# A change to a kernel

A Trainium2 kernel in raw Bass. Each change is traced through the code before it is run; then its result is given, and at the end why.

## The inputs

From the reference program:

~~~python
kernel_name = 'mk_vit_tower_cls_d1_tok_img768_r4_33856c'
~~~

The reference program's inputs, by name, type and shape:

~~~text
x: float32 [64, 224, 224, 3]
cls_tok: float32 [1, 1, 192]
L0_tok_W: float32 [3840, 192]
L0_tok_b: float32 [192]
L0_attn_ww1: float32 [2304, 192]
L0_attn_ww2: float32 [192, 768]
L0_attn_bb2: float32 [192]
L0_attn_sx1: float32 []
L0_attn_zx1: float32 []
L0_attn_sw1: float32 []
L0_attn_zw1: float32 []
L0_attn_sq: float32 []
L0_attn_zq: float32 []
L0_attn_sk: float32 []
L0_attn_zk: float32 []
L0_attn_sa: float32 []
L0_attn_za: float32 []
L0_attn_sv: float32 []
L0_attn_zv: float32 []
L0_attn_sx2: float32 []
L0_attn_zx2: float32 []
L0_attn_sw2: float32 []
L0_attn_zw2: float32 []
L0_ffn_w_in: float32 [1024, 192]
L0_ffn_g_in: float32 [192]
L0_ffn_w_out: float32 [192, 512]
L0_ffn_g_out: float32 [512]
~~~

## The kernel

This version passes the check below. Parts that the changes do not touch are left out, as marked.

~~~python
import concourse.bass as bass
from concourse import mybir
from contextlib import ExitStack
def vit_tower_kernel(nc, xt, w_tok, tok_b, cls_tok, w1t, w2t, bb2, quant, w_in_t, g_in, w_out_t, g_out,
                     h_res, x_int, z_row, out):
    fp32, bf16, i16, i32 = mybir.dt.float32, mybir.dt.bfloat16, mybir.dt.int16, mybir.dt.int32
    ALU = mybir.AluOpType
    ACT = mybir.ActivationFunctionType
    AX = mybir.AxisListType
    B, N, D = out.shape
    HEADS, DH = 12, 64
    INNER = HEADS * DH
    KH = D // 2
    TOK = [(0, 128), (128, N - 128)]
    R1 = N - 128
    GRID = 14
    KC = 6
    HB = B // 2
    HID = g_out.shape[0]
    PACK = 6
# ... lines 21 to 23 left out
    with ctx:
        def sb(name, shape, dt):
            return ctx.enter_context(nc.sbuf_tensor(name, shape, dt))
        def sem(name):
            return ctx.enter_context(nc.semaphore(name))
        def wait(eng, s, value):
            if isinstance(value, int) and value <= 0:
                return
            eng.wait_ge(s, value)
        def wait_apart(eng, s, value):
            wait(eng, s, value)
            if not isinstance(value, int):
                eng.sem_inc(s_apart[eng.engine], 1)
        psum = ctx.enter_context(nc.psum_tensor("psum", [128, 8, 512], fp32))
# ... lines 38 to 54 left out
        NR, NF, ND = KC * 5 * D, 4 * KC * D, 4 * D
        NX, NH = PACK * KC * 128, 2 * PACK * D
# ... lines 57 to 60 left out
        big = sb("big", [128, o_st + 3 * INNER], fp32)
        wraw = big[:, 0:NR].rearrange("p (a b c) -> p a b c", a=KC, b=5)
        weff = big[:, NR:NR + NF].rearrange("p (a b c) -> p a b c", a=4, b=KC)
        wmix = big[:, NR + NF:NR + NF + ND].rearrange("p (a b c) -> p a b c", a=2, b=2)
        xring = big[:, o_x:o_h].rearrange("p (a b) -> p a b", a=PACK)
        hb, hp = [big[:, o_h + k * NH:o_h + (k + 1) * NH].rearrange("p (a b c) -> p a b c", a=2, b=PACK)
# ... lines 67 to 71 left out
        rs = sb("rs", [128, 2, PACK], fp32)
        xi = big[:, o_xi:o_xb].bitcast(i16).rearrange("p (a b) -> p a b", a=PACK)
        xb = big[:, o_xb:o_st].bitcast(bf16).rearrange("p (a b c) -> p a b c", a=2, b=PACK)
# ... lines 75 to 77 left out
        w2b = sb("w2b", [128, KC, D], bf16)
        winb = sb("winb", [KH, 2, 2 * HID], bf16)
        woutb = sb("woutb", [128, 4, D], bf16)
        wsum = sb("wsum", [128, 2], fp32)
        wdeq = sb("wdeq", [128, 2], fp32)
        wsc = sb("wsc", [128, 2], fp32)
        NT16 = (N + 15) // 16 * 16
        xT = sb("xT", [128, 2, 2, 2, NT16], bf16)
        qki = sb("qki", [128, 6, 2, N], i16)
        qkb = sb("qkb", [128, 2, 12, 2, N + 1], bf16)
        vi = sb("vi", [128, 2, 2, INNER], i16)
        vb = sb("vb", [128, 3, 2, INNER], bf16)
        HN, NZ = HEADS * N, 224
        ex = big[:, 0:6 * HN].rearrange("p (i t h n) -> p i t h n", i=3, t=2, h=HEADS)
        zb = big[:, 6 * HN:8 * HN].rearrange("p (i h n) -> p i h n", i=2, h=HEADS)
        o_pt, n_pt = 8 * HN, 2 * HEADS * (N + 1)
# ... lines 94 to 98 left out
        pi = sb("pi", [128, 2, HEADS, N + 1], i16)
        oi = sb("oi", [128, 2, 6, N], i16)
        ob = sb("ob", [128, 6, N + 1], bf16)
        att = sb("att", [128, 2, 2, D], fp32)
# ... lines 103 to 109 stand in the diff
        s_weff0 = sem("weff_step")
        s_weffe = sem("weff_edge_step")
        s_stage_in = sem("stage_loaded")
        s_stage_free = sem("stage_used")
        s_wsum = sem("wsum_ready")
        s_wmean = sem("wmean_summed")
        s_x = [sem(f"x_loaded_{s}") for s in range(PACK)]
        s_emb = sem("embedding_summed")
        s_h = sem("h_ready")
        s_st = sem("stats_ready")
        s_mv = sem("mean_var_ready")
        s_ve = sem("var_eps_ready")
        s_rstd = sem("rstd_ready")
        s_rs = sem("rstd_over_s_ready")
# ... lines 124 to 130 stand in the diff
        evac = {k: sem(f"{k}_read") for k in ("qk", "v", "o", "y")}
        s_qkb = sem("qk_quantised")
        s_vb = sem("v_quantised")
        s_scores = sem("scores_summed")
# ... lines 135 to 146 left out
        s_t = {k: sem("ffn_" + k) for k in (
            "stats", "mean_var", "zc", "amax", "vareps", "x_rms", "step", "factors", "dequant", "xi",
# ... lines 149 to 153 left out
        s_wq = sem("weights_quantised")
        s_wdeq4 = sem("weight_scales_laid_out")
        s_wz = sem("w1_lower_rows_zeroed")
        s_wsc = sem("ternary_scale_step")
        s_t3o = [sem(f"ffn_stored_{p}") for p in range(2)]
        block = ctx.enter_context(nc.Block())
        INSIDE, TOP, BOTTOM, LEFT, RIGHT = 4, 1, 7, 3, 5
        CORNERS = [(0, 2), (6, 8)]
# ... lines 162 to 168 stand in the diff
        def weight_of(cls, chunk):
            quadrants = [(2 * chunk + half) // 3 for half in range(2)]
            hy, hxs = quadrants[0] // 2, [q % 2 for q in quadrants]
            row, col = cls // 3, cls % 3
            by_row = int((row == 0 and hy == 0) or (row == 2 and hy == 1))
            if col == 2 and chunk in MIXED:
                return wmix[:, MIXED.index(chunk), by_row, :]
            by_col = int((col == 0 and 0 in hxs) or (col == 2 and 1 in hxs))
            return weff[:, 2 * by_row + by_col, chunk, :]
        def folds():
            for c in range(KC):
                halves = [(2 * c + half) // 3 for half in range(2)]
                parts = [(0, 128)] if c not in MIXED else [(0, 64), (64, 128)]
                for (p0, p1), quadrant in zip(parts, halves):
                    hy, hx = quadrant // 2, quadrant % 2
                    by_none, by_col, by_row = [wraw[p0:p1, c, 1 + y + 2 * x, :]
                                               for y, x in ((hy, hx), (hy, 1 - hx), (1 - hy, hx))]
                    w = [weff[p0:p1, k, c, :] for k in range(4)]
                    mix = [wmix[p0:p1, MIXED.index(c), k, :] for k in range(2)] if c in MIXED else None
# ... lines 188 to 193 left out
                    yield both, wraw[p0:p1, c, 0, :], by_none
                    yield w[2], both, by_col
                    yield col, both, by_row
                    for dst, src in same:
                        yield dst, src, None
        FOLDS = len(list(folds()))
# ... lines 200 to 234 left out
        x_rows = x_int[0:B * N, :].rearrange("(b n) d -> b n d", b=B)
# ... lines 236 to 251 left out
        wdeq4 = sb("wdeq4", [128, 2, 2], fp32)
        MS, RMS, MAX, T_, A127, INV, S_, F_ = range(8)
        def val(which, par, k, rows, n=None):
            return pt[0:rows, (par, 1 - par)[which], k, which, 0:n]
        def pair_of(t):
            def pair(lag):
                if not isinstance(t, int):
# ... lines 259 to 271 left out
        def pair_rows(dram, j, rows, n):
            return dram[bass.ds(j * 256, rows * n), :].rearrange("(a p) d -> p a d", p=rows)
        def loads_of(j, par):
            return 16 * ((j - par) // 2 + 1) if isinstance(j, int) else 8 * (j - par) + 16
        def over_images(eng, step):
            for b in range(-2, B + 4):
                step(b, b % 2, b % 3)
        def dst_rows(dram, y, x, half, along_x):
            t0 = 1 + y * GRID + x
            img = dram[half * HB:(half + 1) * HB, :, :]
# ... lines 282 to 290 stand in the diff
            sp.dma_start(clsb[:, :], cls_tok.partition_broadcast(B)).then_inc(s_bias, 16)
            sp.wait_ge(s_stepp, 4)
            sp.dma_start(x_int[B * N:B * N + 16, :], vi[0:16, 0, 0, 0:XW].bitcast(bf16)).then_inc(s_xpad, 16)
            def load_pack(i, last=False):
                for s in range(2 if last else PACK):
# ... lines 296 to 314 stand in the diff
                if has_unit(b, -U1):
                    wait_apart(sp, s_zinv, b)
                    wait_apart(sp, s_zb, 48 * (b - 1))
                    for g in range(3):
                        sp.dma_start(z_row[g, :, :], zinv[g:128:32, 0:N]).then_inc(s_zrow, 16)
                    wait_apart(sp, s_zrow, 48 * b)
                    wait_apart(sp, s_pi, 2 * b - 4)
                    for g in range(3):
                        sp.dma_start(zb[:, 1 - par, 4 * g:4 * g + 4, :].rearrange("p h n -> p (h n)"),
                                     z_row[g, :, :].rearrange("h n -> (h n)").partition_broadcast(128))\
                          .then_inc(s_zb, 16)
            for image in range(2):
                load_xT(image)
            over_images(sp, image_step)
            for p in range(2):
                sp.wait_ge(s_added[p], 32 * (B // 2))
            def pair_step(t, par):
                if at := pair_of(t)(0):
                    r, n = at
                    wait_apart(sp, s_t["zc"], t - 1)
                    sp.dma_start(tin[0:r, par, 0:n, :], pair_rows(h_att, t, r, n)).then_inc(s_t3[par], 16)
            over_pairs(sp, pair_step)
            for p in range(2):
# ... lines 338 to 379 stand in the diff
                kind, k, d = PIECES[n]
                if not exists(b, d):
                    return
                im, bank = b + d, bank_of(b, n)
                ip = im % 2
                act.wait_ge(full[kind], PER[kind] * im + k + 1)
                if kind == "qk":
                    if k == 0:
                        wait(act, s_qkb, b + 2)
                    act.activation(qki[:, k, :, :], psum[:, bank, 0:2 * N]
# ... lines 390 to 392 left out
                elif kind == "v":
                    t, half = k // 2, k % 2
                    r, W = TOK[t][1], INNER // 2
                    if k == 0:
                        wait(act, s_vb, im - 1)
                    act.activation(vi[0:r, ip, t, half * W:(half + 1) * W], psum[0:r, bank, 0:W], ACT.Copy,
                                   scale=factor[F_V]).then_inc(evac[kind], 1)
                elif kind == "y":
                    if im > 1:
                        wait(act, s_added[ip], added(im, ip))
                    act.activation(att[:, ip, :, :], psum[:, bank, 0:2 * D].rearrange("p (t d) -> p t d", t=2),
                                   ACT.Copy, scale=factor[F_Y]).then_inc(evac[kind], 1)
                else:
                    if k == 0:
                        wait(act, s_ob, im - 1)
                    act.activation(oi[:, ip, 2 * k:2 * k + 2, :], psum[:, bank, 0:2 * N]
# ... lines 409 to 415 left out
            def image_step(b, par, tri):
                n = 0
                for u in range(U1):
                    U = U1 * b + u
                    if exists(b, 0):
                        g, t, r = u // 2, u % 2, TOK[u % 2][1]
                        act.wait_ge(s_scores, U + 1)
                        wait(act, s_pi, 2 * b - 5 + t)
                        act.activation(ex[0:r, tri, t, 4 * g:4 * g + 4, :].rearrange("p (a h) n -> p a h n", a=2),
                                       psum[0:r, 2 * t:2 * t + 2, 0:2 * N]
                                       .rearrange("p a (h n) -> p a h n", h=2), ACT.Exp,
                                       scale=factor[F_EXP]).then_inc(s_exp, 1)
# ... lines 428 to 433 stand in the diff
                if at := pair(2):
                    r, n = at
                    act.wait_ge(s_t["xT_summed"], t - 1)
                    act.activation(zT3[:, par, 0:n, :, 0:r], psum[0:KH, 4, :].bitcast(i16)[:, 0:512]
                                   .rearrange("p (a c n) -> p a c n", a=2, c=2)[:, 0:n, :, 0:r], ACT.Copy)\
                       .then_inc(s_t["xT_read"], 1)
                if at := pair(5):
                    r, n = at
                    act.wait_ge(s_t["yT_summed"], t - 4)
                    act.activation(yT3[:, 0:n, :, 0:r], psum[:, 5, :].bitcast(i16)
                                   .rearrange("p (a c n) -> p a c n", a=2, c=4)[:, 0:n, :, 0:r], ACT.Copy)\
                       .then_inc(s_t["yT_read"], 1)
                if at := pair(3):
                    r, n = at
                    for a in range(n):
                        act.wait_ge(s_t["hid"], 2 * (t - 3) + a + 1)
                        act.wait_ge(s_t["dequant"], t - 2)
                        wait(act, s_t["y"], 2 * (t - 4) + a + 1)
                        act.activation(silu[0:r, a, :], psum[0:r, 2 * a + 1, :], ACT.Silu,
                                       scale=pt[0:r, oth, F_, 0, a:a + 1]).then_inc(s_t["silu"], 1)
                if at := pair(4):
                    r, n = at
                    act.wait_ge(s_t["factors"], t)
                    wait(act, s_t["yT_summed"], t - 5)
# ... lines 458 to 461 left out
                if at := pair(1):
                    r, n = at
                    act.wait_ge(s_t["factors"], t)
                    wait(act, s_t["xT_summed"], t - 2)
# ... lines 466 to 469 left out
                if at := pair(3):
                    r, n = at
                    for a in range(n):
                        act.wait_ge(s_t["y"], 2 * (t - 3) + a + 1)
                        if a == 0:
                            wait(act, s_t["yms"], t - 4)
                            wait(act, s_t["square"], t - 3)
# ... lines 477 to 487 left out
                if pair(4) or pair(6):
                    wait(act, s_t["o_ready"], min(t - 5, NPAIR) if isinstance(t, int) else t - 5)
# ... lines 490 to 495 left out
            for p in range(2):
                act.wait_ge(s_added[p], 32 * (B // 2))
            over_pairs(act, pair_step)
        @block.gpsimd
        def _(pool):
            nc.gpsimd.memset(ident[:, :], 0.0).then_inc(s_stepp, 1)
            nc.gpsimd.memset(ones[:, :], 1.0).then_inc(s_stepp, 1)
            nc.gpsimd.memset(neg_half[:, :], -0.5).then_inc(s_stepp, 1)
            nc.gpsimd.memset(vi[:, :, :, :], 0.0).then_inc(s_stepp, 1)
# ... lines 505 to 514 stand in the diff
                pool.wait_ge(s_weffe, count + 1)
            pool.wait_ge(s_bias, 80)
            pool.wait_ge(s_step, CONST_STEPS)
            def pack_factors(i, par, k, s0, s1, r):
                wait_apart(pool, s_mv, k + 1)
                nc.gpsimd.tensor_scalar(ve[0:r, s0:s1], mv[0:r, par, s0:s1, 1], LN_EPS, None, ALU.add)\
                    .then_inc(s_ve, 1)
                wait_apart(pool, s_ve, k + 1)
                nc.gpsimd.tensor_tensor(rstd[0:r, s0:s1], ve[0:r, s0:s1], neg_half[0:r, s0:s1], ALU.pow)\
                    .then_inc(s_rstd, 1)
                wait_apart(pool, s_rstd, k + 1)
# ... lines 526 to 532 stand in the diff
            for i in range(2):
                pack_factors(i, i, i, 0, PACK, 128)
            with pool.Fori(0, LAST // 2 - 1) as i:
                for par in range(2):
                    pack_factors(2 * i + 2 + par, par, 2 * i + 2 + par, 0, PACK, 128)
# ... lines 538 to 543 stand in the diff
                        pool.dma_start(h_res[bass.ds(b - 4, 1), t0:t0 + r, :].rearrange("a n d -> (a n) d"),
                                       att[0:r, par, t, :], accum_op=ALU.add).then_inc(s_added[par], 16)
            over_images(pool, image_step)
            def pair_step(t, par):
                pair, oth, g = pair_of(t), 1 - par, nc.gpsimd
                if at := pair(4):
# ... lines 550 to 552 left out
                    g.tensor_scalar(val(1, par, MS, r, n), val(1, par, T_, r, n), 1.0 / HID, RMS_EPS,
                                    ALU.mult, ALU.add).then_inc(s_t["yms"], 1)
# ... lines 555 to 557 left out
                if at := pair(0):
# ... lines 559 to 561 left out
                    g.tensor_scalar(val(0, par, MS, r, n), mv3[0:r, par, 0:n, 1], 1.0 + RMS_EPS,
                                    LN_EPS * RMS_EPS, ALU.mult, ALU.add).then_inc(s_t["vareps"], 1)
# ... lines 564 to 566 left out
                if at := pair(3):
                    r, n = at
                    for a in range(n):
                        pool.wait_ge(s_t["y"], 2 * (t - 3) + a + 1)
                        if a == 0:
                            wait(pool, s_t["yi"], t - 4)
                        g.tensor_tensor(yg[0:r, oth, a, :], yy[0:r, a, :], goutb[0:r, :], ALU.mult)\
                            .then_inc(s_t["yg"], 1)
            over_pairs(pool, pair_step)
# ... lines 576 to 586 stand in the diff
                ins.then_inc(s_step, 1)
                n[0] += 1
                dve.wait_ge(s_step, n[0])
            const(v.reciprocal(inv[:, :], sc[:, :]))
            const(v.tensor_copy(zi[:, :], sc[:, :]))
            const(v.tensor_copy(zr[:, :], zi[:, :]))
            const(v.tensor_scalar(lo[:, :], zr[:, :], -1.0, None, ALU.mult))
            const(v.tensor_scalar(hi[:, :], zr[:, :], -1.0, 15.0, ALU.mult, ALU.add))
            def col(t, k):
                return t[:, k:k + 1]
            const(v.tensor_tensor(col(prod, 0), col(sc, SX1), col(sc, SW1), ALU.mult))
            const(v.tensor_tensor(col(fac, F_Q), col(prod, 0), col(inv, SQ), ALU.mult))
            const(v.tensor_tensor(col(fac, F_K), col(prod, 0), col(inv, SK), ALU.mult))
            const(v.tensor_tensor(col(fac, F_V), col(prod, 0), col(inv, SV), ALU.mult))
            const(v.tensor_tensor(col(prod, 1), col(sc, SQ), col(sc, SK), ALU.mult))
            const(v.tensor_scalar(col(fac, F_EXP), col(prod, 1), float(DH) ** -0.5, None, ALU.mult))
            const(v.tensor_tensor(col(prod, 2), col(sc, SA), col(sc, SV), ALU.mult))
            const(v.tensor_tensor(col(fac, F_O), col(prod, 2), col(inv, SX2), ALU.mult))
            const(v.tensor_tensor(col(fac, F_Y), col(sc, SX2), col(sc, SW2), ALU.mult))
# ... lines 606 to 609 left out
            const(v.memset(qkb[:, :, :, :, N:N + 1], 0.0))
            const(v.memset(ob[:, :, N:N + 1], 0.0))
# ... lines 612 to 616 left out
            def clip(dst, src, s, r, which):
                return v.tensor_scalar(dst, src, lo[0:r, which:which + 1], hi[0:r, which:which + 1],
                                       ALU.max, ALU.min)
            def slot_stats(k, s, par, r, tile=None):
                if tile is None:
                    v.tensor_copy(hb[0:r, par, s, :], clsb[0:r, :]).then_inc(s_h, 1)
                else:
                    dve.wait_ge(s_emb, tile + 1)
                    v.tensor_tensor(hb[0:r, par, s, :], psum[0:r, s, 0:D], tokb[0:r, :], ALU.add).then_inc(s_h, 1)
                dve.wait_ge(s_h, k + 1)
                v.bn_stats(st[0:r, s, :], hb[0:r, par, s, :]).then_inc(s_st, 1)
            def quantise(i, par, k, s0, s1, r):
                dve.wait_ge(s_rs, k + 1)
                for s in range(s0, s1):
                    ins = v.tensor_scalar(xi[0:r, s, :], hb[0:r, par, s, :], mv[0:r, par, s, 0:1],
                                          rs[0:r, par, s:s + 1], ALU.subtract, ALU.mult)
# ... lines 633 to 639 stand in the diff
                if not isinstance(i, int) or i > 1:
                    dve.wait_ge(s_hp, i - 1)
                for s in range(PACK):
                    slot_stats(PACK * i + s, s, par, 128, PACK * i + s)
                wait_apart(dve, s_st, PACK * (i + 1))
                for s in range(PACK):
                    ins = v.bn_aggr(mv[:, par, s, :], st[:, s, :])
                ins.then_inc(s_mv, 1)
                if not isinstance(i, int) or i > 0:
                    quantise(i - 1, 1 - par, i - 1, 0, PACK, 128)
# ... lines 650 to 654 left out
            def quantise_weight(n, rows, cols, dst, scale, low, high):
                v.tensor_scalar(stage_i[0:rows, 0:cols], stage[0:rows, 0:cols], scale, None, ALU.mult)\
                    .then_inc(s_stage_free, 1)
                dve.wait_ge(s_stage_free, n + 1)
                v.tensor_scalar(dst, stage_i[0:rows, 0:cols], low, high, ALU.max, ALU.min).then_inc(s_wq, 1)
# ... lines 660 to 673 stand in the diff
                    dve.wait_ge(s_stage_in, 16 * ((0, 1, 2, 4).index(n_w) + 1))
                if n_w == 0:
                    quantise_weight(0, 128, 6 * INNER, w1b[:, :, :].rearrange("p c n -> p (c n)"),
                                    inv[:, SW1:SW1 + 1], lo[:, ZW1:ZW1 + 1], hi[:, ZW1:ZW1 + 1])
                    dve.wait_ge(s_wq, 1)
                    v.memset(w1b[64:128, 1, :], 0.0).then_inc(s_wz, 1)
                elif n_w == 1:
                    quantise_weight(1, 128, KC * D, w2b[:, :, :].rearrange("p c n -> p (c n)"),
                                    inv[:, SW2:SW2 + 1], lo[:, ZW2:ZW2 + 1], hi[:, ZW2:ZW2 + 1])
# ... lines 683 to 699 stand in the diff
            for s in range(2):
# ... lines 701 to 708 stand in the diff
                    r = TOK[t][1]
                    dve.wait_ge(s_pi, 2 * image + t + 1)
                    wait(dve, full["o"], 3 * (image - 1))
                    clip(pT[0:r, ip, t, :, 0:N], pi[0:r, t, :, 0:N], None, r, ZA).then_inc(s_pb, 1)
                def normalise(image, ip, it, t):
                    r = TOK[t][1]
                    dve.wait_ge(s_zb, 48 * (image + 1))
                    dve.wait_ge(s_exp, U1 * (image + 1))
                    wait(dve, s_pb, 2 * image + t - 1)
                    v.tensor_tensor(pi[0:r, t, :, 0:N], ex[0:r, it, t, :, :], zb[0:r, ip, :, :],
                                    ALU.mult).then_inc(s_pi, 1)
                def clip_qk(half):
                    e = pair_base(b)
                    dve.wait_ge(evac["qk"], 6 * (b + 3))
                    wait(dve, s_scores, U1 * (e - 2))
                    clip(qkb[:, e // 2 % 2, 6 * half:6 * half + 6, :, 0:N].rearrange("p c i n -> p (c i) n"),
                         qki[:, :, :, :].rearrange("p c i n -> p (c i) n"), None,
                         128, (ZQ, ZK)[half]).then_inc(s_qkb, 1)
                if has_unit(b, -3 * U1):
                    clip_probs(b - 3, nxt, 1)
                if has_unit(b, -U1):
                    dve.wait_ge(evac["v"], 4 * b)
                    wait(dve, full["o"], 3 * (b - 3))
                    clip(vb[:, (tri + 2) % 3, :, :], vi[:, nxt, :, :], None, 128, ZV).then_inc(s_vb, 1)
                    dve.wait_ge(s_zsum, b)
                    wait(dve, s_zti, b - 1)
                    v.transpose(zt[:, :, :].rearrange("p a b -> p (a b)"), psum[:, 4, 0:NZ]).then_inc(s_zt, 1)
                    dve.wait_ge(s_zt, b)
                    wait(dve, s_zinv, b - 1)
                    v.reciprocal(zti[:, :, 0:3], zt[:, :, 0:3]).then_inc(s_zti, 1)
                    dve.wait_ge(s_zti, b)
                    wait(dve, s_zrow, 48 * (b - 1))
                    v.transpose(zinv[:, :], zti[:, :, :].rearrange("p a b -> p (a b)")).then_inc(s_zinv, 1)
                if has_unit(b, -4 * U1):
                    dve.wait_ge(evac["o"], 3 * b - 9)
                    wait(dve, full["y"], b - 4)
                    clip(ob[:, :, 0:N], oi[:, par, :, :], None, 128, ZX2).then_inc(s_ob, 1)
# ... lines 746 to 753 left out
            for k in range(2):
                v.tensor_copy(wdeq4[:, k, :], wdeq[:, k:k + 1].to_broadcast([128, 2])).then_inc(s_wdeq4, 1)
            dve.wait_ge(s_wdeq4, 2)
            def pair_step(t, par):
                pair, oth = pair_of(t), 1 - par
                V = lambda k: pt[:, oth, k, :, :]
                step = s_t["step"]
                def factors(phase):
# ... lines 762 to 764 left out
                    if phase == 0:
# ... lines 766 to 771 left out
                        v.tensor_tensor(V(T_), V(RMS), V(MAX), ALU.mult).then_inc(step, 1)
                    elif phase == 1:
                        dve.wait_ge(step, 3 * t - 2)
                        v.tensor_scalar(V(A127), V(T_), Q_EPS, 1.0 / 127.0, ALU.max, ALU.mult).then_inc(step, 1)
                    elif phase == 2:
                        dve.wait_ge(step, 3 * t - 1)
                        v.reciprocal(V(INV), V(A127)).then_inc(step, 1)
                    elif phase == 3:
# ... lines 780 to 786 stand in the diff
                        if a == 0:
                            dve.wait_ge(s_t["mean_var"], t + 1)
                            wait(dve, s_t["xi"], t - 1)
                        ins = v.scalar_tensor_tensor(zc[0:r, par, a, :], tin[0:r, par, a, :],
                                                     mv3[0:r, par, a, 0:1], ginb[0:r, :],
                                                     ALU.subtract, ALU.mult)
# ... lines 793 to 800 left out
                if at := pair(4):
                    rr, nn = at
                    dve.wait_ge(s_t["yg"], 2 * (t - 4) + nn)
                    v.tensor_reduce(val(1, par, MAX, rr, nn), yg[0:rr, par, 0:nn, :], AX.X, ALU.max,
# ... lines 805 to 822 left out
                if at := pair(3):
                    rr, nn = at
                    for a in range(nn):
                        dve.wait_ge(s_t["silu"], 2 * (t - 3) + a + 1)
                        wait(dve, s_t["yg"], 2 * (t - 4) + a + 1)
                        if a == 0:
                            wait(dve, s_t["square"], t - 3)
                        v.scalar_tensor_tensor(yy[0:rr, a, :], psum[0:rr, 2 * a, :], pt[0:rr, oth, F_, 0, a:a + 1],
                                               silu[0:rr, a, :], ALU.mult, ALU.mult).then_inc(s_t["y"], 1)
# ... lines 832 to 834 left out
                if at := pair(5):
                    r, n = at
                    dve.wait_ge(s_t["o_summed"], t - 4)
                    dve.wait_ge(s_t["dequant"], t - 1)
                    dve.wait_ge(s_t3b[oth], loads_of(t - 5, oth))
                    if not isinstance(t, int) or t > 6:
                        dve.wait_ge(s_t3o[oth], loads_of(t - 7, oth))
                    for a in range(n):
                        ins = v.scalar_tensor_tensor(oo[0:r, oth, a, :], psum[0:r, 6, a * D:(a + 1) * D],
                                                     pt[0:r, par, F_, 1, a:a + 1], tres[0:r, oth, a, :],
                                                     ALU.mult, ALU.add)
# ... lines 846 to 848 left out
        def _(pe):
            mm = nc.tensor.matmul
            def tile(s, cls, p0, r):
                for c in range(KC):
                    last = mm(psum[p0:p0 + r, s, 0:D], xring[:, s, c * 128 + p0:c * 128 + p0 + r],
                              weight_of(cls, c), start=(c == 0), stop=(c == KC - 1))
                return last
            def pack(i, cls):
                for s in range(PACK):
# ... lines 858 to 865 stand in the diff
                pe.wait_ge(s_weffe, FOLDS)
                pack(P_IN + n, cls)
                if n % 2 == 1:
                    k = n // 2
                    rows = KH if k == 0 else 128
                    pe.wait_ge(s_wsum, k + 1)
                    mm(psum[:, 7, k:k + 1], ones[0:rows, :], wsum[0:rows, k:k + 1], start=True, stop=True)\
                        .then_inc(s_wmean, 1)
            for s, pair in enumerate(CORNERS):
                pe.wait_ge(s_x[s], 16 * N_PACKS)
                pe.wait_ge(s_h, PACK * (LAST - 1) + s + 1)
                for side, cls in enumerate(pair):
# ... lines 878 to 884 stand in the diff
                if kind == "qk":
                    ch = (6 * (b % 2) + k) * 128
                    return slice(0, 128), 2 * N, w1b[:, :, ch:ch + 128], xT[:, pair_base(b) // 2 % 2, :, :, 0:N]
                (t0, r), W, im = TOK[k // 2], INNER // 2, b + 1
                c0 = 2 * INNER + k % 2 * W
                return slice(0, r), W, xT[:, im // 2 % 2, :, im % 2, t0:t0 + r], w1b[:, :, c0:c0 + W]
            def projections(b, u):
# ... lines 892 to 895 left out
                for im in (pair_base(b), pair_base(b) + 1) if kind == "qk" else (b + 1,):
                    pe.wait_ge(s_xT[im % 4], 16 * (im // 4 + 1))
                for i, (bank, rows, n, left, right) in enumerate(pair):
                    if prior := before(b, FIRST[u] + i):
                        wait(pe, evac[prior[0]], prior[1])
                    for c in range(2):
                        last = mm(psum[rows, bank, 0:n], left[:, c], right[:, c], start=(c == 0), stop=(c == 1))
                    last.then_inc(full[kind], 1)
            def out_projection(b, n):
# ... lines 905 to 908 left out
                if prior := before(b, n):
                    wait(pe, evac[prior[0]], prior[1])
                pe.wait_ge(s_ob, im + 1)
                for t, (t0, r) in enumerate(TOK):
                    for c in range(6):
                        last = mm(psum[0:r, bank, t * D:(t + 1) * D], ob[:, c, t0:t0 + r], w2b[:, c, :],
                                  start=(c == 0), stop=(c == 5))
                last.then_inc(full[kind], 1)
            def weighted_values(b, tri, n):
# ... lines 918 to 921 left out
                if prior := before(b, n):
                    wait(pe, evac[prior[0]], prior[1])
                pe.wait_ge(s_pb, 2 * im + 2)
                pe.wait_ge(s_vb, im + 1)
                for c in range(2):
                    for t, r in ((0, 128), (1, R1)):
                        for i in range(2):
                            head, j = 4 * k + 2 * c + i, 4 * k + ORD.index(2 * c + i)
                            last = mm(psum[i * DH:(i + 1) * DH, bank, c * N:(c + 1) * N],
                                      vb[0:r, (tri + d) % 3, t, head * DH:(head + 1) * DH],
                                      pT[0:r, im % 2, t, j, 0:N], start=(t == 0), stop=(t == 1))
                last.then_inc(full[kind], 1)
            def scores(b, par, u):
                if exists(b, 1 if u == 5 else 0):
# ... lines 936 to 940 left out
                    wait(pe, s_exp, U1 * b + u)
                    for i in range(4):
                        head, po = 4 * (w // 2) + i, (i % 2) * DH
                        c = head // 2
                        last = mm(psum[0:r, 2 * (w % 2) + i % 2, (i // 2) * N:(i // 2 + 1) * N],
                                  qk[po:po + DH, 6 + c, t0:t0 + r], qk[po:po + DH, c, 0:N],
                                  start=True, stop=True)
                    last.then_inc(s_scores, 1)
            def sums(b, tri, u):
                for w in ((u - 2) % U1, (u - 1) % U1) if has_unit(b, u - 1) else ():
                    image, it, t, r = ((b, tri) if u else (b - 1, (tri + 2) % 3)) + (w % 2, TOK[w % 2][1])
                    pe.wait_ge(s_exp, U1 * image + w + 1)
                    if w == 0:
                        wait(pe, s_zt, image)
                    for j in range(4):
                        last = mm(psum[32 * j:32 * j + 32, 4, 0:N], sa_hot[0:r, w // 2, :],
                                  ex[0:r, it, t, 4 * (w // 2) + j, :], start=(w == 0), stop=(w == 5))
                    if w == 5:
                        last.then_inc(s_zsum, 1)
# ... lines 960 to 971 left out
            pe.wait_ge(evac["y"], B)
            def pair_step(t, par):
                pair, oth = pair_of(t), 1 - par
                if at := pair(3):
                    r, n = at
                    pe.wait_ge(s_t["xT_read"], t - 2)
                    for a in range(n):
                        wait(pe, s_t["y"], 2 * (t - 4) + a + 1)
                        for half in (1, 0):
                            for c in range(2):
                                last = mm(psum[0:r, 2 * a + half, :], zT3[:, oth, a, c, 0:r],
                                          winb[:, c, half * HID:(half + 1) * HID],
                                          start=(c == 0), stop=(c == 1))
                        last.then_inc(s_t["hid"], 1)
                if at := pair(2):
                    r, n = at
                    pe.wait_ge(s_t["xi"], t - 1)
                    wait(pe, s_t["xT_read"], t - 2)
                    dst = psum[0:KH, 4, :].bitcast(bf16)[:, 0:512].rearrange("p (a c n) -> p a c n", a=2, c=2)
                    for a in range(n):
                        for c in range(2):
                            last = nc.tensor.transpose(dst[:, a, c, 0:r], zi3[0:r, par, a, c * KH:(c + 1) * KH].bitcast(bf16),
                                                       ident[0:r, 0:r])
                    last.then_inc(s_t["xT_summed"], 1)
                if at := pair(5):
                    r, n = at
                    pe.wait_ge(s_t["yi"], t - 4)
                    wait(pe, s_t["yT_read"], t - 5)
                    dst = psum[:, 5, :].bitcast(bf16).rearrange("p (a c n) -> p a c n", a=2, c=4)
                    for a in range(n):
                        for c in range(4):
                            last = nc.tensor.transpose(dst[:, a, c, 0:r], yi3[0:r, oth, a, c * 128:(c + 1) * 128].bitcast(bf16),
                                                       ident[0:r, 0:r])
                    last.then_inc(s_t["yT_summed"], 1)
                if at := pair(5):
                    r, n = at
                    pe.wait_ge(s_t["yT_read"], t - 4)
                    wait(pe, s_t["o_ready"], t - 5)
                    for a in range(n):
                        for c in range(4):
# ... lines 1012 to 1017 stand in the diff
    import concourse.bacc as bacc
    from concourse.bass_utils import run_bass_kernel_spmd
    x = np.asarray(inputs["x"])
    B, IMG, _, C = x.shape
    P, G = 16, 14
    D = inputs["L0_tok_W"].shape[1]
    v = x.reshape(B, G, 2, P // 2, G, 2, P // 2, C).transpose(0, 1, 4, 2, 5, 3, 6, 7).reshape(B, G, G, 768)
    h = B // 2
    def along_x(y):
# ... lines 1027 to 1029 left out
    tiles = [along_x(y) for y in range(1, 13)] + [along_x(0), along_x(13), along_y(0), along_y(13)]
    tiles += [np.stack([v[:, y, 0], v[:, y, 13]]).reshape(1, 128, 768) for y in (0, 13)]
    xt = np.concatenate(tiles).reshape(98, 128, 6, 128).transpose(0, 3, 2, 1).reshape(98, 128, 768)
    w = np.asarray(inputs["L0_tok_W"]).reshape(2, P // 2, 2, P // 2, 5, C, D).transpose(0, 2, 1, 3, 5, 4, 6)
    w = w.reshape(6, 128, 5, D).transpose(1, 0, 2, 3)
# ... lines 1035 to 1040 left out
    arrays = {
        "xt": xt, "w_tok": w, "tok_b": inputs["L0_tok_b"], "cls_tok": np.asarray(inputs["cls_tok"]).reshape(D),
# ... lines 1043 to 1052 left out
    N = G * G + 1
    h_res = nc.dram_tensor("h_res", (B, N, D), mybir.dt.float32, kind="Internal").ap()
    x_int = nc.dram_tensor("x_int", (B * N + 16, 256), mybir.dt.bfloat16, kind="Internal").ap()
# ... lines 1056 to 1060 left out
~~~

## The check

Each version is built for the chip and then run in the instruction-level simulator with its race detector on. The run must end, and the outputs must be finite and agree with the reference within bounds. A version can fail by a data race, a semaphore race, a deadlock, NaN or inf, wrong values, a read of memory that it has not written, or a refusal by the build. The simulator fills memory that was never written with NaN and refuses most reads of bytes that still belong to an earlier tile.

## Change 1, to the kernel above

~~~diff
--- before.py
+++ after.py
@@ -103,7 +103,7 @@
         s_quant = sem("quant_loaded")
         s_apart = {e: sem(f"waited_{n}") for n, e in enumerate(
             (nc.sync.engine, nc.vector.engine, nc.gpsimd.engine))}
-        s_wraw = sem("wraw_loaded")
+        s_wraw = [sem(f"wraw_loaded_{c}") for c in range(KC)]
         s_bias = sem("biases_loaded")
         s_step = sem("dve_constant_step")
         s_stepp = sem("pool_constant_step")
@@ -124,7 +124,8 @@
         s_xi = sem("x_int16_ready")
         s_xb = sem("x_quantised")
         s_hp = sem("h_plus_bias_ready")
-        s_st1 = [sem(f"stage1_stored_{p}") for p in range(2)]
+        s_h1 = [sem(f"h_stored_{p}") for p in range(2)]
+        s_x1 = [sem(f"x_stored_{p}") for p in range(2)]
         s_xpad = sem("x_rows_padded")
         s_xT = [sem(f"xT_loaded_{p}") for p in range(4)]
         full = {k: sem(f"{k}_summed") for k in ("qk", "v", "o", "y")}
@@ -162,7 +163,7 @@
         P_IN = GRID - 2
         N_PACKS = P_IN + 5
         LAST = P_IN + 4
-        STORED = [PACK * LAST * 16 + 16 * 10, PACK * LAST * 16]
+        STORED = [PACK * LAST * 8 + 16 * 5, PACK * LAST * 8]
         CONST_STEPS = 24
         PEEL = P_IN - 2
         MIXED = (1, 4)
@@ -282,9 +283,23 @@
             if along_x:
                 return img[:, bass.ds(t0, 4), :]
             return img[:, t0:t0 + 3 * GRID + 1:GRID, :]
+        LATE = LAST - 3
+        def tile_rows(dram, i, s):
+            g, half = s // 2, s % 2
+            if not isinstance(i, int) or i < P_IN:
+                return dst_rows(dram, i + 1, 1 + 4 * g, half, True)
+            y, x, along_x = [(0, 1, True), (GRID - 1, 1, True), (1, 0, False), (1, GRID - 1, False)][i - P_IN]
+            return dst_rows(dram, y, x + 4 * g, half, True) if along_x else dst_rows(dram, y + 4 * g, x, half, False)
+        def corner_rows(dram):
+            for c, (y, x) in enumerate([(0, 0), (0, GRID - 1), (GRID - 1, 0), (GRID - 1, GRID - 1)]):
+                p0 = (c % 2) * B
+                yield (p0, p0 + B, c // 2), dram[:, 1 + y * GRID + x, :]
+            yield (0, B, 2), dram[:, 0, :]
         @block.sync
         def _(sp):
-            sp.dma_start(wraw[:, :, :, :], w_tok).then_inc(s_wraw, 16)
+            for c in range(KC):
+                sp.dma_start(wraw[:, c, :, :], w_tok[:, c, :, :]).then_inc(s_wraw[c], 16)
+                sp.dma_start(xring[:, c, :], xt[c:c + 1, :, :].rearrange("a p n -> p (a n)")).then_inc(s_x[c], 16)
             sp.dma_start(sc[:, :], quant.partition_broadcast(128)).then_inc(s_quant, 16)
             for dst, src in ((tokb, tok_b), (bb2b, bb2), (ginb, g_in), (goutb, g_out)):
                 sp.dma_start(dst[:, :], src.partition_broadcast(128)).then_inc(s_bias, 16)
@@ -296,19 +311,38 @@
                     wait_apart(sp, s_emb, PACK * i + s - PACK + 1)
                     sp.dma_start(xring[:, s, :], xt[bass.ds(PACK * i + s, 1), :, :]
                                  .rearrange("a p n -> p (a n)")).then_inc(s_x[s], 16)
-            load_pack(0)
             with sp.Fori(1, P_IN) as i:
                 load_pack(i)
             for i in range(P_IN, LAST):
                 load_pack(i)
             load_pack(LAST, last=True)
+            def store_h(i):
+                sp.wait_ge(s_hp, i + 1)
+                for s in range(PACK):
+                    sp.dma_start(tile_rows(h_res, i, s), hp[:, i % 2, s, :]).then_inc(s_h1[i % 2], 16)
+            for i in range(LATE, LAST - 1):
+                store_h(i)
+            sp.wait_ge(s_xb, LAST)
+            for s in range(PACK // 2, PACK):
+                sp.dma_start(tile_rows(x_rows, LAST - 1, s), xb[:, 1, s, :]).then_inc(s_x1[1], 16)
+            sp.wait_ge(s_xb, LAST + 2)
+            for rows, dst in list(corner_rows(x_rows))[0:2]:
+                sp.dma_start(dst, xb[rows[0]:rows[1], 0, rows[2], :]).then_inc(s_x1[0], 16)
             for p in range(2):
-                sp.wait_ge(s_st1[p], STORED[p])
+                sp.wait_ge(s_x1[p], STORED[p])
             sp.wait_ge(s_xpad, 16)
             def load_xT(image):
                 sp.dma_start_transpose(xT[:, image // 2 % 2, :, image % 2, :], x_int[image * N:image * N + NT16, :])\
                   .then_inc(s_xT[image % 4], 16)
             def image_step(b, par, tri):
+                if b == 0:
+                    store_h(LAST - 1)
+                    sp.wait_ge(s_hp, LAST + 2)
+                    for rows, dst in corner_rows(h_res):
+                        sp.dma_start(dst, hp[rows[0]:rows[1], 0, rows[2], :]).then_inc(s_h1[0], 16)
+                if b == 1:
+                    for p in range(2):
+                        sp.wait_ge(s_h1[p], STORED[p])
                 if exists(b, 4):
                     wait_apart(sp, full["v"], 4 * (b + 1))
                     load_xT(b + 4)
@@ -338,42 +372,31 @@
                 sp.wait_ge(s_t3o[p], loads_of(NPAIR - 1 - (NPAIR - 1 - p) % 2, p))
         @block.scalar
         def _(act):
-            def store(par, y, x, half, s, along_x):
-                for src, dram in ((hp, h_res), (xb, x_rows)):
-                    act.dma_start(dst_rows(dram, y, x, half, along_x),
-                                  src[:, par, s, :]).then_inc(s_st1[par], 16)
-            def store_pack(i, par, y, x, along_x):
+            def store_pack(i, par, with_h, tiles=PACK):
                 act.wait_ge(s_xb, i + 1)
-                act.wait_ge(s_hp, i + 1)
-                for s in range(PACK):
-                    g, half = s // 2, s % 2
-                    if along_x:
-                        store(par, y, x + 4 * g, half, s, True)
-                    else:
-                        store(par, y + 4 * g, x, half, s, False)
+                if with_h:
+                    act.wait_ge(s_hp, i + 1)
+                for s in range(tiles):
+                    act.dma_start(tile_rows(x_rows, i, s), xb[:, par, s, :]).then_inc(s_x1[par], 16)
+                    if with_h:
+                        act.dma_start(tile_rows(h_res, i, s), hp[:, par, s, :]).then_inc(s_h1[par], 16)
             def load_weight(n):
                 w = (w1t, w2t, w_in_t, w_out_t)[n]
                 wait(act, s_stage_free, n)
                 act.dma_start(stage[0:w.shape[0], 0:w.shape[1]], w).then_inc(s_stage_in, 16)
             act.wait_ge(s_weffe, FOLDS)
-            act.wait_ge(s_weff0, 4)
+            act.wait_ge(s_weff0, KC)
             load_weight(0)
             with act.Fori(0, PEEL // 2) as i:
                 for par in range(2):
-                    store_pack(2 * i + par, par, 2 * i + par + 1, 1, True)
+                    store_pack(2 * i + par, par, True)
             for i in range(PEEL, LAST):
                 if (i - PEEL) in (0, 1, 3):
                     load_weight((0, 1, 3).index(i - PEEL) + 1)
-                border = [(0, 1, True), (GRID - 1, 1, True), (1, 0, False), (1, GRID - 1, False)]
-                store_pack(i, i % 2, *((i + 1, 1, True) if i < P_IN else border[i - P_IN]))
+                store_pack(i, i % 2, i < LATE, PACK if i < LAST - 1 else PACK // 2)
             act.wait_ge(s_xb, LAST + 2)
-            act.wait_ge(s_hp, LAST + 2)
-            corners = [(0, 0), (0, GRID - 1), (GRID - 1, 0), (GRID - 1, GRID - 1)]
-            for src, dram in ((xb, x_rows), (hp, h_res)):
-                for c, (y, x) in enumerate(corners):
-                    p0 = (c % 2) * B
-                    act.dma_start(dram[:, 1 + y * GRID + x, :], src[p0:p0 + B, 0, c // 2, :]).then_inc(s_st1[0], 16)
-                act.dma_start(dram[:, 0, :], src[0:B, 0, 2, :]).then_inc(s_st1[0], 16)
+            for rows, dst in list(corner_rows(x_rows))[2:]:
+                act.dma_start(dst, xb[rows[0]:rows[1], 0, rows[2], :]).then_inc(s_x1[0], 16)
             def added(image, par):
                 return 32 * ((image - par) // 2) if isinstance(image, int) else 16 * (image - par)
             def read_piece(b, par, n):
@@ -428,6 +451,7 @@
                     for _ in SLOTS[u]:
                         read_piece(b, par, n)
                         n += 1
+            act.wait_ge(s_stage_free, 4)
             over_images(act, image_step)
             def pair_step(t, par):
                 pair, oth = pair_of(t), 1 - par
@@ -505,10 +529,11 @@
             pool.wait_ge(s_stepp, 4)
             nc.gpsimd.affine_select(out=ident[:, :], in_=ident[:, :], compare_op=ALU.not_equal, fill=1.0,
                                     base=0, pattern=[[-1, 128]], channel_multiplier=1).then_inc(s_stepp, 1)
-            pool.wait_ge(s_wraw, 16)
+            for c in range(KC):
+                pool.wait_ge(s_wraw[c], 16)
             for count, (dst, one, two) in enumerate(folds()):
                 if two is None:
-                    pool.wait_ge(s_weff0, 4)
+                    pool.wait_ge(s_weff0, KC)
                     nc.gpsimd.tensor_copy(dst, one).then_inc(s_weffe, 1)
                 else:
                     nc.gpsimd.tensor_tensor(dst, one, two, ALU.add).then_inc(s_weffe, 1)
@@ -526,7 +551,7 @@
                 nc.gpsimd.tensor_scalar(rs[0:r, par, s0:s1], rstd[0:r, s0:s1], inv[0:r, SX1:SX1 + 1], None,
                                         ALU.mult).then_inc(s_rs, 1)
                 if not isinstance(i, int) or i > 1:
-                    wait_apart(pool, s_st1[par], 16 * PACK * (i - par))
+                    wait_apart(pool, s_h1[par], 8 * PACK * (i - par))
                 nc.gpsimd.tensor_tensor(hp[0:r, par, s0:s1, :], hb[0:r, par, s0:s1, :],
                                         bb2b[0:r, :].unsqueeze(1).to_broadcast([r, s1 - s0, D]), ALU.add)\
                     .then_inc(s_hp, 1)
@@ -538,6 +563,9 @@
             pack_factors(LAST, 0, LAST, 2, 3, B)
             pack_factors(LAST, 0, LAST + 1, 0, 2, 128)
             def image_step(b, par, tri):
+                if b == 4:
+                    for p in range(2):
+                        pool.wait_ge(s_h1[p], STORED[p])
                 if has_unit(b, -4 * U1):
                     wait_apart(pool, evac["y"], b - 3)
                     for t, (t0, r) in enumerate(TOK):
@@ -576,11 +604,10 @@
         @block.vector
         def _(dve):
             v = nc.vector
-            dve.wait_ge(s_wraw, 16)
-            for k in range(1, 5):
-                v.tensor_tensor(weff[:, 0, :, :], wraw[:, :, 0, :] if k == 1 else weff[:, 0, :, :],
-                                wraw[:, :, k, :], ALU.add).then_inc(s_weff0, 1)
-                dve.wait_ge(s_weff0, k)
+            for c in range(KC):
+                dve.wait_ge(s_wraw[c], 16)
+                v.tensor_reduce(weff[:, 0, c, :], wraw[:, c, :, :].rearrange("p k d -> p d k"), AX.X, ALU.add)\
+                    .then_inc(s_weff0, 1)
             dve.wait_ge(s_quant, 16)
             n = [0]
             def const(ins):
@@ -633,7 +660,7 @@
                 ins.then_inc(s_xi, 1)
                 dve.wait_ge(s_xi, k + 1)
                 if not isinstance(i, int) or i > 1:
-                    wait(dve, s_st1[par], 16 * PACK * (i - par))
+                    wait(dve, s_x1[par], 8 * PACK * (i - par))
                 clip(xb[0:r, par, s0:s1, 0:D], xi[0:r, s0:s1, :], None, r, ZX1)
                 clip(xb[0:r, par, s0:s1, D:XW], xi[0:r, s0:s1, 128:D], None, r, ZX1).then_inc(s_xb, 1)
             def pack_step(i, par):
@@ -660,14 +687,13 @@
             def ternary_sum(k, rows, cols):
                 v.tensor_reduce(wsum[0:rows, k:k + 1], stage[0:rows, 0:cols], AX.X, ALU.add,
                                 apply_absolute_value=True).then_inc(s_wsum, 1)
-            def ternary_weight(n, k, rows, cols, dst):
+            def ternary_scale(k, rows, cols):
                 dve.wait_ge(s_wmean, k + 1)
                 v.tensor_scalar(wdeq[:, k:k + 1], psum[:, 7, k:k + 1], 1.0 / (rows * cols), Q_EPS,
                                 ALU.mult, ALU.max).then_inc(s_wsc, 1)
                 dve.wait_ge(s_wsc, 2 * k + 1)
                 v.reciprocal(wsc[:, k:k + 1], wdeq[:, k:k + 1]).then_inc(s_wsc, 1)
                 dve.wait_ge(s_wsc, 2 * k + 2)
-                quantise_weight(n, rows, cols, dst, wsc[0:rows, k:k + 1], -1.0, 1.0)
             for n_w, i in enumerate(range(PEEL, LAST)):
                 pack_step(i, i % 2)
                 if n_w in (0, 1, 2, 4):
@@ -683,17 +709,18 @@
                 elif n_w == 2:
                     ternary_sum(0, KH, 4 * HID)
                 elif n_w == 3:
-                    ternary_weight(2, 0, KH, 4 * HID, winb[:, :, :].rearrange("p c n -> p (c n)"))
+                    ternary_scale(0, KH, 4 * HID)
+                    quantise_weight(2, KH, 4 * HID, winb[:, :, :].rearrange("p c n -> p (c n)"),
+                                    wsc[0:KH, 0:1], -1.0, 1.0)
                 elif n_w == 4:
                     ternary_sum(1, 128, 4 * D)
                 else:
-                    ternary_weight(3, 1, 128, 4 * D, woutb[:, :, :].rearrange("p c n -> p (c n)"))
+                    ternary_scale(1, 128, 4 * D)
             K = PACK * LAST
             dve.wait_ge(s_hp, LAST - 1)
             slot_stats(K, 2, 0, B)
             dve.wait_ge(s_st, K + 1)
             v.bn_aggr(mv[0:B, 0, 2, :], st[0:B, 2, :]).then_inc(s_mv, 1)
-            quantise(LAST - 1, 1, LAST - 1, 0, PACK, 128)
             for s in range(2):
                 slot_stats(K + 1 + s, s, 0, 128, K + s)
             dve.wait_ge(s_st, K + 3)
@@ -701,8 +728,12 @@
                 ins = v.bn_aggr(mv[:, 0, s, :], st[:, s, :])
             ins.then_inc(s_mv, 1)
             v.memset(psum[:, 4, N:NZ], 1.0).then_inc(s_pad, 1)
+            quantise(LAST - 1, 1, LAST - 1, 0, PACK, 128)
+            dve.wait_ge(s_xb, LAST)
             quantise(LAST, 0, LAST, 2, 3, B)
             quantise(LAST, 0, LAST + 1, 0, 2, 128)
+            quantise_weight(3, 128, 4 * D, woutb[:, :, :].rearrange("p c n -> p (c n)"), wsc[:, 1:2], -1.0, 1.0)
+            dve.wait_ge(s_wq, 4)
             def image_step(b, par, tri):
                 nxt = 1 - par
                 def clip_probs(image, ip, t):
@@ -780,7 +811,8 @@
                         dve.wait_ge(step, 3 * t)
                         v.tensor_tensor(V(S_), V(INV), V(RMS), ALU.mult).then_inc(s_t["factors"], 1)
                     else:
-                        v.tensor_tensor(V(F_), V(A127), wdeq4[:, :, :], ALU.mult).then_inc(s_t["dequant"], 1)
+                        v.scalar_tensor_tensor(V(F_), V(A127), 1.0, wdeq4[:, :, :], ALU.mult, ALU.mult)\
+                            .then_inc(s_t["dequant"], 1)
                 def centre(a):
                     if (at := pair(0)) and a < at[1]:
                         r, n = at
@@ -858,8 +890,16 @@
                     pe.wait_ge(s_x[s], 16 * (i + 1))
                     wait(pe, s_h, PACK * (i - 1) + s + 1)
                     tile(s, cls, 0, 128).then_inc(s_emb, 1)
-            pe.wait_ge(s_weff0, 4)
-            pack(0, INSIDE)
+            for d in range(PACK + KC - 1):
+                for s in range(PACK):
+                    c = d - s
+                    if 0 <= c < KC:
+                        pe.wait_ge(s_weff0, c + 1)
+                        pe.wait_ge(s_x[s], 16)
+                        last = mm(psum[:, s, 0:D], xring[:, s, c * 128:(c + 1) * 128], weight_of(INSIDE, c),
+                                  start=(c == 0), stop=(c == KC - 1))
+                        if c == KC - 1:
+                            last.then_inc(s_emb, 1)
             with pe.Fori(1, P_IN) as i:
                 pack(i, INSIDE)
             for n, cls in enumerate([TOP, BOTTOM, LEFT, RIGHT]):
@@ -878,7 +918,8 @@
                     last = tile(s, cls, side * B, B)
                 last.then_inc(s_emb, 1)
             pe.wait_ge(s_h, PACK * LAST + 3)
-            pe.wait_ge(s_wq, 4)
+            pe.wait_ge(s_wq, 2)
+            pe.wait_ge(s_wsc, 3)
             pe.wait_ge(s_pad, 1)
             pe.wait_ge(s_wz, 1)
             def part(b, kind, k):
@@ -1012,6 +1053,7 @@
                             last = mm(psum[0:r, 6, a * D:(a + 1) * D], yT3[:, a, c, 0:r], woutb[:, c, :],
                                       start=(c == 0), stop=(c == 3))
                     last.then_inc(s_t["o_summed"], 1)
+            pe.wait_ge(s_wq, 4)
             over_pairs(pe, pair_step)
 def kernel(**inputs):
     import numpy as np
~~~

### Trace

1. Hunks in order.
- Semaphores: `s_wraw` becomes six, and `s_st1` splits into `s_h1` and `s_x1`. `STORED` is halved per kind.
- New helpers are `LATE`, `tile_rows` and `corner_rows`.
- SP: `wraw` is loaded by chunk, interleaved with pack 0 of `xring`. SP takes late `hp` stores, half of pack 15's `xb` and two x corners; the remaining h stores run at b == 0, with a wait at b == 1.
- ACT: `store_pack` is slimmer and a `s_stage_free` 4 wait is added.
- Pool: six `s_wraw` waits, `s_weff0` KC, `s_h1` waits, and a b == 4 wait.
- DVE: `tensor_reduce` builds `weff[:, 0]`. `quantise(LAST - 1...)` and the fourth `quantise_weight` move later. A `scalar_tensor_tensor` replaces a multiply.
- PE: pack 0 runs diagonally; `s_wq` 2 plus `s_wsc` 3 gate attention, and `s_wq` 4 gates the pair loop.

2. Numbers: GRID 14 gives P_IN = 12, LAST = 16, PEEL = 10, LATE = 13. STORED is [768+80, 768]. Each parity holds 8 packs of 6 stores, and 6·16 = 96, so 8·96 = 768; five corner stores add 80. The constants agree.

3. Loads. `xring[:, c, :]` takes tile c, and PACK = KC = 6, so slots match pack 0. The removed `load_pack(0)` had values s-5 <= 0, hence no wait is lost. Pack 1 still waits `s_emb` >= s+1 before it overwrites slot s.

4. `weff[:, 0, c, :]`: the view "p k d -> p d k" reduces k, giving [128, D], which matches the output. It is fp32 in SBUF and legal on VectorE along the free dimension. Six increments come from one engine in order; chunk c is read at `s_weff0` >= c+1 by PE, and at KC by pool copies; ACT waits for KC before `load_weight(0)`. Summation order is a rounding matter.

5. PE diagonal: for d = 0 only (s=0, c=0); for d = 5, slots 0..5 with c = 5..0, and slot 0 ends; for d = 10 slot 5 ends. Are the open groups safe together? Each sits in its own bank s, and the Trainium skill's PSUM page confines a `first_mm` clear to that bank. One slot ends per d, in order 0..5, so `s_emb` counts tiles as `dve.wait_ge(s_emb, tile + 1)` expects. DVE reads bank 0 from d = 6, when PE is in banks 1..5. `weight_of(INSIDE, c)` yields `weff[:, 0, c, :]`.

6. x stores. `wait(dve, s_x1[par], 8 * PACK * (i - par))`: i = 2 needs 96, pack 0; i = 3 needs 96, pack 1; i = 15 needs 672, packs 1..13; i = 16 needs 768, packs 0..14. All of those come from ACT with six tiles. Pack 15 is split: ACT slots 0..2, SP slots 3..5, both after `s_xb` 16. Corners: SP takes two, ACT three, after `s_xb` 18. Can two issuers satisfy a wait early? Mixed increments start only after the DVE waits have passed (`s_xb` follows them), and the remaining wait is the full total.

7. h stores: ACT does i <= 12, SP 13 and 14, then 15 at b == 0. Pool: i = 13 needs 576 (1..11); i = 14 needs 672 (0..12); i = 15 needs 672 (1..11 plus 13 from SP); i = 16 needs 768 (with 14 from SP). SP's store i waits `s_hp` i+1, which follows the pool wait for i, so partial counts do not mix. Rows 16 and 17 both wait 768, and corners wait `s_hp` 18.

8. Deadlock on SP: `store_h(13)` stands behind `load_pack(LAST, last=True)`, needing `s_emb` 91 and 92. These need PE pack 15, so `s_h` 85, 86 from DVE `pack_step(14)`, which waits `s_hp` 13; hp(12) needs only 576 from ACT. No dependence on SP's late stores. Then `s_hp` 14 and 15 come without them, and hp(15), hp(16) follow from stores 13 and 14. DVE's `s_hp` 15 is hp(14), needing ACT stores alone. The chain closes.

9. Moved `quantise(15)`: `slot_stats` for corners now overwrites `hb` parity 0 first, while quantise(15) reads parity 1. Parity 0 was last read by quantise(14) inside `pack_step(15)`, covered by that call's own `s_xi` wait, and by hp(14), covered by `dve.wait_ge(s_hp, LAST - 1)`. `mv` parity 0 is likewise finished. `s_mv` still reaches 17, then 18. `s_xi` and `s_xb` keep order 16, 17, 18.

10. Fourth weight. `s_wsc` 3 means DVE has read `psum[:, 7, 1]`, so PE may reuse bank 7. Attention needs w1b and w2b: `s_wq` 2 and `s_wz`. winb and woutb are read only in the pair loop, after `pe.wait_ge(s_wq, 4)`. Is the stage overwritten while still read? Its address is left out. ACT waits `s_stage_free` 4 before its image steps, after the stage's last read. The second instruction reads `stage_i`; `ex` needs scores, which need `s_qkb`, issued by DVE after `dve.wait_ge(s_wq, 4)`. pT is written by DVE later still.

11. Overlay of `hp` by `zb` and later `big` tenants: the hp stores now outlive the x stores. `zb` is first written by SP at b = 1, after `sp.wait_ge(s_h1[p], STORED[p])` for both p, in SP order. pT follows `s_pi`, which follows `s_zb`. `ex` ends at 6·HN = 14184 words; wraw, weff and wmix take 11136 and xring 4608 more, putting hb at about 15744 if o_x follows directly (the offsets are left out). Thus `ex` would overlay only weights and xring, which PE has finished reading before scores.

12. `h_res`: accumulating DMAs begin at b = 4, and `if b == 4` waits both totals in pool order first. `over_images` is a Python loop, so the b tests are plain integers. SP stores at b == 0 wait `s_hp` 16 and then 18, which nothing in attention holds back. `x_int`: load_xT follows both `s_x1` totals and `s_xpad`.

13. Row addresses: `tile_rows` gives y = i+1, x = 1+4g for i < 12, and the same border list; corners use (c % 2)·B and slot c//2 as before.

14. `scalar_tensor_tensor(V(F_), V(A127), 1.0, wdeq4, mult, mult)` is the same product, all SBUF, with an immediate scalar.

15. No fault is found. The riskiest new access is the late SP read of `hp` beside `zb` and pT; the b == 1 wait on `s_h1` closes it. Residual doubt lies in the left-out overlay offsets. The forecast is a pass.

Verdict before the run: it passes the check (chance of passing: 85 in 100).

### Result

The version passed the check.

## Why change 1 passed

A near version failed with a data race:

~~~text
RaceCondition: Single-core race (core 0)
WRITE(big) without proper synchronization with prior op READ(big) which is DVE instruction #468, but this WRITE is only synchronized with DVE instructions through #467.
Prior Instruction I-6388 : DVE TensorScalarPtr wait:S[x_stored_1]>=672 out=[dt.bfloat16@big_set+43392:[[49536, 128], [256, 6], [1, 192]]] in=[dt.int16@big_set+40704:[[49536, 128], [1, 1152]], dt.float32@lo_set+1:[[16, 128], [1, 1]], dt.float32@hi_set+1:[[16, 128], [1, 1]]] op0=AluOpType.max reverse0=False op1=AluOpType.min reverse1=False apply_transpose=False is_tensor_scalar_addr=False is_scalar_tensor_tensor=False is_tensor_tensor_scan=False negate_second_output=False 
[cut]
~~~

From that version to this one:

~~~diff
--- before.py
+++ after.py
@@ -358,5 +358,6 @@
                                      z_row[g, :, :].rearrange("h n -> (h n)").partition_broadcast(128))\
                           .then_inc(s_zb, 16)
-            load_xT(0)
+            for image in range(2):
+                load_xT(image)
             over_images(sp, image_step)
             for p in range(2):
@@ -397,7 +398,4 @@
             for rows, dst in list(corner_rows(x_rows))[2:]:
                 act.dma_start(dst, xb[rows[0]:rows[1], 0, rows[2], :]).then_inc(s_x1[0], 16)
-            for p in range(2):
-                act.wait_ge(s_x1[p], STORED[p])
-            act.dma_start_transpose(xT[:, 0, :, 1, :], x_int[N:N + NT16, :]).then_inc(s_xT[1], 16)
             def added(image, par):
                 return 32 * ((image - par) // 2) if isinstance(image, int) else 16 * (image - par)
@@ -732,4 +730,5 @@
             v.memset(psum[:, 4, N:NZ], 1.0).then_inc(s_pad, 1)
             quantise(LAST - 1, 1, LAST - 1, 0, PACK, 128)
+            dve.wait_ge(s_xb, LAST)
             quantise(LAST, 0, LAST, 2, 3, B)
             quantise(LAST, 0, LAST + 1, 0, 2, 128)
~~~

The easiest place to break is the moved `quantise(LAST - 1, 1, LAST - 1, 0, PACK, 128)`. Its two clips read all six slots of `xi`, and `quantise(LAST, 0, LAST, 2, 3, B)` then writes slot 2 of that single-copy buffer. The next call's `dve.wait_ge(s_rs, k + 1)` needs only `s_mv` 17, raised before the moved call, so it says nothing about those clips. Before the move, `slot_stats` and its own-engine waits on `s_h` and `s_st` stood between. `dve.wait_ge(s_xb, LAST)` now does that job: `s_xb` rises on the second clip, the last reader.

The near version lacks this line. Its message names a DVE clip waiting for `x_stored_1` 672, which is 8·6·14, so i = 15. It writes 192 columns, so it is the first clip of that quantise. The later write is ordered only through #467, likely the last `tensor_scalar` proved by `s_xi`; #468 is that clip. The cut message does not name the writer; slot 2 of `xi` is likely. The rule, from the message and the added wait, is that the checker wants a proven wait or an explicit drain even between two DVE instructions, when the later one overwrites what the earlier one reads. The Vector page measures only read-after-write without a wait; write-after-read on a chip is not run.

The trace in hindsight. The forecast was right, but step 9, which decided the moved quantise, checked `hb`, `mv` and counts and left out reuse of `xi`; step 1 omitted the added `dve.wait_ge(s_xb, LAST)`. The chosen riskiest access was `hp` beside `zb`.

Step 5 is false in "DVE reads bank 0 from d = 6": slot 0's last matmul is issued first within d = 5 and raises `s_emb`, so the read can start while d = 5 still runs banks 1..5. Banks still differ.

Step 11 rested on left-out offsets. The message supports them: int16 offset 40704 is word 20352, equal to 15744 + 2·2304. The pass settles its overlay doubt for the simulator.

To carry over. When a call that reads a single-copy scratch buffer is moved directly before another call that overwrites it on the same engine, check which completion wait used to stand between them and whether an equivalent one was added.
